# A change to a kernel

A Trainium2 kernel in Tile for eight cores. Each change is traced through the code before it is run; then its result is given, and at the end why.

## The inputs

From the reference program:

~~~python
kernel_name = 'mk_sandwich_d1_jaxref_r8_ef7f6a'
~~~

The reference program's inputs, by name, type and shape, before any split over the cores:

~~~text
L0_attn_hidden_states: bfloat16 [2, 2048, 256]
L0_attn_Wqkv: bfloat16 [4096, 256]
L0_attn_bqkv: bfloat16 [4096]
L0_attn_Wz: bfloat16 [2048, 256]
L0_attn_bz: bfloat16 [2048]
L0_attn_Wb: bfloat16 [16, 256]
L0_attn_bb: bfloat16 [16]
L0_attn_Wa: bfloat16 [16, 256]
L0_attn_ba: bfloat16 [16]
L0_attn_conv_w: bfloat16 [4096, 4]
L0_attn_conv_b: bfloat16 [4096]
L0_attn_dt_bias: bfloat16 [16]
L0_attn_A_log: bfloat16 [16]
L0_attn_norm_w: bfloat16 [128]
L0_attn_Wout: bfloat16 [256, 2048]
L0_attn_bout: bfloat16 [256]
L0_ffn_sw1: bfloat16 [128, 256]
L0_ffn_swg: bfloat16 [128, 256]
L0_ffn_sw2: bfloat16 [256, 128]
L0_ffn_rw1: bfloat16 [16, 128, 64]
L0_ffn_rwg: bfloat16 [16, 128, 64]
L0_ffn_rw2: bfloat16 [16, 64, 128]
L0_ffn_Wg: bfloat16 [16, 256]
L0_ffn_Wdown: bfloat16 [64, 256]
L0_ffn_Wup: bfloat16 [256, 64]
L0_ffn_biases: bfloat16 [16]
~~~

## The kernel

This version passes the check below. Parts that the changes do not touch are left out, as marked.

~~~python
import numpy as np
import concourse.bass as bass
from concourse import mybir
DT = mybir.dt
F32, F16, BF16 = DT.float32, DT.float16, DT.bfloat16
AF = mybir.ActivationFunctionType
ALU = mybir.AluOpType
AX = mybir.AxisListType
GROUPS = [list(range(8))]
NC = 16
G4 = ("core_b", "hbm")
def input_shard_spec():
    return {
        "L0_attn_Wz": (G4, None),
        "L0_attn_bz": (G4,),
        "L0_attn_Wb": (G4, None),
        "L0_attn_bb": (G4,),
        "L0_attn_Wa": (G4, None),
        "L0_attn_ba": (G4,),
        "L0_attn_dt_bias": (G4,),
        "L0_attn_A_log": (G4,),
        "L0_attn_Wout": (None, G4),
    }
def _table():
    p = np.arange(128)[:, None]
    f = np.arange(128)[None, :]
    ident = (p == f).astype(np.float32)
    mneg = np.where(f < p, -30000.0, 0.0).astype(np.float32)
    f32 = np.arange(32)[None, :]
    nst = np.where(f32 > p % 32, -1.0, 0.0).astype(np.float32)
    i32 = (f32 == p % 32).astype(np.float32)
    sel = np.zeros((128, 8, 128), np.float32)
    for q in range(8):
        sel[2 * q, q, :64] = 1.0
        sel[2 * q + 1, q, 64:] = 1.0
    r = p % 32
    hd = p // 32
    one = r * 0 + 1
    cols = [
        -1.0 * np.isin(r, (1, 2, 4, 5, 17, 18)),
        -1.0 * np.isin(r, (2, 5, 18)),
        -1.0 * (r < 3) + np.isin(r, (16, 17, 18)),
        1.0 * np.isin(r, (3, 4, 5)),
        1.0 * (r < 16),
        1.0 - 2.0 * (p < 4),
    ]
    cols += [1.0 * np.isin(r, (3, 4, 5)) * (hd == h) for h in range(4)]
    cols += [1.0 * np.isin(r, (0, 1, 2, 16, 17, 18)) * (hd == h) for h in range(4)]
    cols = [c.astype(np.float32) for c in cols]
    ex = np.zeros((128, 128), np.float32)
    for h in range(4):
        ex[h, 32 * h:32 * h + 16] = 1.0
        ex[4 + h, 32 * h + 16:32 * h + 32] = -1.0
    return np.ascontiguousarray(
        np.concatenate([ident] + cols + [nst, i32, ex, mneg, sel.reshape(128, 1024)], axis=1)
    )
def kernel(tc, ins, outs):
    nc = tc.nc
    A = {k[len("L0_attn_"):]: v for k, v in ins.items() if k.startswith("L0_attn_")}
    Fi = {k[len("L0_ffn_"):]: v for k, v in ins.items() if k.startswith("L0_ffn_")}
    out = outs[0]
    V, S, PE, P, SY = nc.vector, nc.scalar, nc.tensor, nc.gpsimd, nc.sync
    pid = nc.partition_id()
    g = pid % 4
    brow = (pid // 4) * 2048
    tbl = _table()
    table = nc.inline_tensor(tbl, name="ctable")
    ab = np.zeros((2, 128, 2, 128), np.float32)
    for b in range(2):
        ab[b, :, b, :] = np.eye(128)
    abt = nc.inline_tensor(ab.reshape(256, 256), name="abtable")
    from contextlib import ExitStack
    es = ExitStack()
    with es:
        cp = es.enter_context(tc.sbuf_pool(name="const", bufs=1))
        ps = es.enter_context(tc.psum_pool(name="ps", bufs=1))
        def ptile0(tag, shape, dtype=F32):
            bufs = 1
            return ps.tile(shape, dtype, name="ps" + tag, tag=tag, bufs=bufs)
        ptile = ptile0
        rot = [0]
        def rtile(shape, dtype=F32):
            rot[0] += 1
            return ptile0("CDFO"[rot[0] % 4], shape, dtype)
        cnt = [0]
        def evac(o, i):
            cnt[0] += 1
            if cnt[0] % 2:
                V.tensor_copy(o, i)
            else:
                S.activation(o, i, AF.Copy)
        B4 = [128, 4, 128]
        id16 = cp.tile([128, 128], F16, name="id16")
        idb = cp.tile([128, 128], BF16, name="idb")
        mneg = cp.tile(B4, F16, name="mneg")
        nst = cp.tile([128, 32], F16, name="nst")
        i32 = cp.tile([128, 32], F16, name="i32")
        ones_b = cp.tile([128, 128], BF16, name="ones_b")
        ones_h = cp.tile([128, 128], F16, name="ones_h")
        sel16 = cp.tile([16, 8, 128], F16, name="sel16")
        epst = cp.tile([128, 4], F32, name="epst")
        mhalf = cp.tile([128, 4], F32, name="mhalf")
        V.memset(epst[:, 0:1], 1e-5)
        V.memset(epst[:, 1:2], 1e-6)
        V.memset(epst[:, 2:3], 1.0)
        V.memset(mhalf[:], -0.5)
        V.memset(ones_b[:], 1.0)
        V.memset(ones_h[:], 1.0)
        bp = es.enter_context(tc.sbuf_pool(name="big", bufs=1))
        qk = bp.tile([128, 4, 2048], F16, name="qk")
        Kt = bp.tile([128, NC, 2, 128], F16, name="Kt")
        hT = bp.tile([128, 2, 4 + 2048], F16, name="hT")
        WTv = bp.tile([128, 2, 4, 512], F16, name="WTv")
        WzT = bp.tile([128, 2, 512], F16, name="WzT")
        gcol = bp.tile([128, NC, 4], F32, name="gcol")
        ecol = bp.tile([128, NC, 4], F16, name="ecol")
        gend = bp.tile([128, 4, NC], F32, name="gend")
        WoT = bp.tile([128, 4, 256], F16, name="WoT")
        nqe = bp.tile([128, NC, 2], F32, name="nqe")
        rw1T = bp.tile([128, 8, 128], BF16, name="rw1T")
        rwgT = bp.tile([128, 8, 128], BF16, name="rwgT")
        rw2T = bp.tile([128, 8, 128], BF16, name="rw2T")
        sw1T = bp.tile([128, 2, 128], BF16, name="sw1T")
        swgT = bp.tile([128, 2, 128], BF16, name="swgT")
        sw2T = bp.tile([128, 256], BF16, name="sw2T")
        WgT = bp.tile([128, 2, 16], BF16, name="WgT")
        WdT = bp.tile([128, 2, 128], BF16, name="WdT")
        WupT = bp.tile([128, 256], BF16, name="WupT")
        idAB = bp.tile([128, 2, 128], F16, name="idAB")
        xo = bp.tile([128, 4, 256], BF16, name="xo")
        boutr = bp.tile([1, 256], BF16, name="boutr")
        bias_b = bp.tile([128, 16], BF16, name="bias_b")
        with tc.sbuf_pool(name="p1", bufs=1, side="right") as p1, tc.sbuf_pool(name="p1w", bufs=2, side="right") as pw2:
            WTq = p1.tile([128, 2, 4, 512], F16, name="WTq")
            scol = p1.tile([128, 1], F32, name="scol")
            WabT = p1.tile([128, 2, 128], F16, name="WabT")
            idt = p1.tile([128, 334], F32, name="idt")
            idf = idt[:, 0:128]
            mcol = [idt[:, 128 + i:129 + i] for i in range(14)]
            set6 = S.preload_act_table_set("natural_log_exp_and_others")
            with tc.sbuf_pool(name="p0", bufs=1) as p0, tc.sbuf_pool(name="p0w", bufs=3) as pw:
                xb = p0.tile([128, NC, 256], BF16, name="xb")
                xflat = A["hidden_states"][:, :, :].rearrange("b s d -> (b s) d")
                for i in range(4):
                    if i == 1:
                        SY.dma_start(out=idt[:], in_=table[:, 0:334])
                    SY.dma_start(
                        out=xb[:, 4 * i:4 * i + 4, :],
                        in_=xflat[bass.ds(brow + 512 * i, 512), :].rearrange("(c p) d -> p c d", p=128),
                    )
                W8 = p0.tile([8, 256], BF16, name="W8")
                c8 = p0.tile([8, 3], BF16, name="c8")
                Wn = p0.tile([128, 12, 256], BF16, name="Wn")
                cw = p0.tile([128, 8, 4], BF16, name="cw")
                cb = p0.tile([128, 8], BF16, name="cb")
                bq = p0.tile([128, 12], BF16, name="bq")
# ... lines 157 to 162 left out
                for (o, n, base, mul) in ((0, 2, 0, 256), (2, 2, 1024, 256), (4, 4, 2048, 512)):
                    rows = bass.ds(g * mul + base, n * 128)
                    SY.dma_start(out=Wn[:, o:o + n, :], in_=A["Wqkv"][rows, :].rearrange("(c p) d -> p c d", p=128))
                    P.dma_start(out=cw[:, o:o + n, :], in_=A["conv_w"][rows, :].rearrange("(c p) d -> p c d", p=128))
                    P.dma_start(out=cb[:, o:o + n], in_=A["conv_b"][rows].rearrange("(c p) -> p c", p=128))
                    P.dma_start(out=bq[:, o:o + n], in_=A["bqkv"][rows].rearrange("(c p) -> p c", p=128))
                P.dma_start(out=bq[:, 8:12], in_=A["bz"][:].rearrange("(c p) -> p c", p=128))
                SY.dma_start(out=Wn[:, 8:12, :], in_=A["Wz"][:, :].rearrange("(c p) d -> p c d", p=128))
                tab = p0.tile([128, 128], F32, name="tab")
                tabs = p0.tile([16, 1024], F32, name="tabs")
                SY.dma_start(out=tab[:], in_=table[:, 334:462])
                SY.dma_start(out=tabs[:], in_=table[0:16, 462:1486])
                Wo = p0.tile([128, 2, 512], BF16, name="Wo")
                SY.dma_start(out=Wo[:], in_=A["Wout"][:, :].rearrange("(c p) d -> p c d", p=128))
                nw = p0.tile([128, 1], BF16, name="nw")
                SY.dma_start(out=nw[:], in_=A["norm_w"][:].unsqueeze(1))
                f1 = p0.tile([128, 16, 64], BF16, name="f1")
                fg = p0.tile([128, 16, 64], BF16, name="fg")
                f2 = p0.tile([128, 8, 128], BF16, name="f2")
                SY.dma_start(out=f1[:], in_=Fi["rw1"][:, :, :].rearrange("e h l -> h e l"))
                SY.dma_start(out=fg[:], in_=Fi["rwg"][:, :, :].rearrange("e h l -> h e l"))
                SY.dma_start(out=f2[:], in_=Fi["rw2"][:, :, :].rearrange("(q e) l h -> (e l) q h", e=2))
                s1 = p0.tile([128, 256], BF16, name="s1")
                sg = p0.tile([128, 256], BF16, name="sg")
                s2 = p0.tile([128, 2, 128], BF16, name="s2")
                wg = p0.tile([16, 256], BF16, name="wg")
                wd = p0.tile([128, 256], BF16, name="wd")
                wu = p0.tile([128, 2, 2, 64], BF16, name="wu")
                SY.dma_start(out=s1[:], in_=Fi["sw1"][:, :])
                SY.dma_start(out=sg[:], in_=Fi["swg"][:, :])
                SY.dma_start(out=s2[:], in_=Fi["sw2"][:, :].rearrange("(c p) d -> p c d", p=128))
                SY.dma_start(out=wg[:], in_=Fi["Wg"][:, :])
                SY.dma_start(out=wd[0:64, :], in_=Fi["Wdown"][:, :])
                SY.dma_start(out=wd[64:128, :], in_=Fi["Wdown"][:, :])
                for i in range(2):
                    SY.dma_start(out=wu[:, :, i, :], in_=Fi["Wup"][:, :].rearrange("(c p) d -> p c d", p=128))
                SY.dma_start(out=boutr[:], in_=A["bout"][:].unsqueeze(0))
                SY.dma_start(out=bias_b[:], in_=Fi["biases"][:].unsqueeze(0).to_broadcast([128, 16]))
                abf = p0.tile([128, 2, 128], F32, name="abf")
                SY.dma_start(out=abf[:], in_=abt[bass.ds((pid // 4) * 128, 128), :].rearrange("p (a b) -> p a b", a=2))
                SY.dma_start(out=xo[:], in_=xflat[bass.ds(brow + g * 128, 1664), :].rearrange("(r q) d -> q r d", q=128)[:, 0:13:4, :])
                V.tensor_copy(id16[:], idf)
                msel = p1.tile([128, 4], BF16, name="msel")
                V.tensor_copy(msel[:], idt[:, 134:138])
                V.memset(hT[:, :, 0:4], 0.0)
                mv = p0.tile([128, NC, 2], F32, name="mv")
                rs = p0.tile([128, NC], F32, name="rs")
                nb = p0.tile([128, NC], F32, name="nb")
                for i in range(4):
                    for c in range(4 * i, 4 * i + 4):
                        st = pw.tile([128, 6], F32, name="st")
# ... lines 214 to 221 left out
                    for c in range(4 * i, 4 * i + 4):
                        h = pw.tile([128, 256], F16, name="h")
                        if c % 2:
                            S.activation(h[:], xb[:, c, :], AF.Identity, scale=rs[:, c:c + 1], bias=nb[:, c:c + 1])
                        else:
                            V.tensor_scalar(h[:], xb[:, c, :], rs[:, c:c + 1], nb[:, c:c + 1], ALU.mult, ALU.add)
                        for hf in range(2):
# ... lines 229 to 232 left out
                ex16 = p0.tile([8, 128], F16, name="ex16")
                V.tensor_copy(ex16[:], exf)
                r8 = p0.tile([8, 4], F32, name="r8")
                junk8 = p0.tile([8, 256], BF16, name="junk8")
                S.activation(junk8[:], W8[:], AF.Copy, accum_out=r8[:, 0:1])
                V.tensor_tensor(r8[:, 1:2], c8[:, 0:1], c8[:, 1:2], ALU.add)
                V.tensor_tensor(r8[:, 1:2], r8[:, 1:2], r8[:, 0:1], ALU.subtract)
                V.tensor_scalar(r8[:, 1:2], r8[:, 1:2], 1.0 / 256, None, ALU.mult)
                W8t = p0.tile([8, 256], F16, name="W8t")
# ... lines 242 to 244 left out
                pt = ptile("C", [128, 4, 128])
# ... lines 246 to 250 left out
                Lb = p1.tile([128, 2048], BF16, name="Lb")
                Rb = p1.tile([128, 4, 2048], BF16, name="Rb")
                rmask = p1.tile([128, 512], F32, name="rmask")
# ... lines 254 to 256 left out
                rsw = p0.tile([128, 12], F32, name="rsw")
                cbf = p0.tile([128, 8], F32, name="cbf")
                Wt = p0.tile([128, 12, 256], F16, name="Wt")
                def wprep(ct0):
                    cs = slice(ct0, ct0 + 4)
                    for ct in range(ct0, ct0 + 4):
                        junk = pw.tile([128, 256], BF16, name="junk")
                        S.activation(junk[:], Wn[:, ct, :], AF.Copy, accum_out=rsw[:, ct:ct + 1])
                    V.tensor_tensor(rsw[:, cs], bq[:, cs], rsw[:, cs], ALU.subtract)
                    V.tensor_scalar(rsw[:, cs], rsw[:, cs], 1.0 / 256, None, ALU.mult)
                    for ct in range(ct0, ct0 + 4):
# ... lines 268 to 276 left out
                    for ct in range(ct0, ct0 + 4):
                        dg = pw.tile(B4, F16, name="dg")
                        P.tensor_tensor(dg[:], id16[:].unsqueeze(1).to_broadcast(B4), cw[:, ct, :].unsqueeze(2).to_broadcast(B4), ALU.mult)
                        db = pw.tile([128, 128], F16, name="db")
                        V.tensor_scalar(db[:], id16[:], cbf[:, ct:ct + 1], None, ALU.mult)
                        for hf in range(2):
                            pt = rtile(B4)
                            PE.matmul(pt[:], Wt[:, ct, 128 * hf:128 * hf + 128], dg[:], start=True, stop=False, skip_group_check=True)
                            PE.matmul(pt[:, 3, :], ones_h[:], db[:], start=False, stop=True, skip_group_check=True)
                            dst = WTq if ct < 4 else WTv
                            evac(dst[:, hf, :, 128 * (ct % 4):128 * (ct % 4) + 128], pt[:])
                wprep(0)
                gts = []
                for hv in range(4):
                    GA = pw2.tile([128, 512], F32, name="GA", bufs=4)
                    sp = pw2.tile([128, 512], F32, name="sp", bufs=4)
                    t0 = 4 + 512 * hv
                    pg = ptile("DF"[hv % 2], [128, 512])
                    for hf in range(2):
                        PE.matmul(pg[:], WabT[:, hf, :], hT[:, hf, t0:t0 + 512], start=hf == 0, stop=hf == 1)
                    S.activation(sp[:], pg[:], AF.Abs)
                    V.tensor_scalar(GA[:], pg[:], 0.0, None, ALU.max)
                    S.activation(sp[:], sp[:], AF.Exp, scale=-1.0)
                    lastg = S.activation(sp[:], sp[:], AF.Ln, bias=epst[:, 2:3])
                    gts.append((GA, sp))
                def qkproj(tt, ct):
                    rot[0] += 1
                    pq = ptile("B%d" % (rot[0] % 3), [128, 512])
                    n = 0
                    for k in range(4):
                        for hf in range(2):
                            o = 4 + 512 * tt + k - 3
                            PE.matmul(pq[:], WTq[:, hf, k, 128 * ct:128 * ct + 128], hT[:, hf, o:o + 512], start=n == 0, stop=n == 7)
                            n += 1
                    return S.activation(qk[:, ct, 512 * tt:512 * tt + 512], pq[:], AF.Silu)
                def knorm(tt):
                    tsl = slice(512 * tt, 512 * tt + 512)
                    sq = pw2.tile([128, 2, 512], BF16, name="sq")
                    V.tensor_tensor(sq[:], qk[:, 2:4, tsl], qk[:, 2:4, tsl], ALU.mult)
                    pn = ptile("A", [128, 4, 2])
                    for c in range(4):
                        for kh in range(2):
                            PE.matmul(pn[:, c, kh:kh + 1], sq[:, kh, 128 * c:128 * c + 128], ones_b[:, 0:1], start=True, stop=True)
                    nk = pw2.tile([128, 4, 2], F32, name="nk")
                    V.tensor_scalar(nk[:], pn[:], 1e-6, None, ALU.add)
                    rk = pw2.tile([128, 4, 2], F16, name="rk")
                    P.tensor_tensor(rk[:], nk[:], mhalf[:, 0:1].unsqueeze(2).to_broadcast([128, 4, 2]), ALU.pow)
                    return rk
                def kscale(tt, rk):
                    tsl = slice(512 * tt, 512 * tt + 512)
                    for kh in range(2):
                        pn = ptile("A", [128, 512])
                        for c in range(4):
                            PE.matmul(pn[:, 128 * c:128 * c + 128], rk[:, c, kh:kh + 1].to_broadcast([128, 128]), id16[:], start=True, stop=True)
                        V.tensor_tensor(qk[:, 2 + kh, tsl], qk[:, 2 + kh, tsl], pn[:], ALU.mult)
                def ktr(tt):
                    for c in range(4 * tt, 4 * tt + 4, 2):
                        pt = ptile("A", B4, F16)
                        for i in range(4):
                            PE.transpose(pt[:, i, :], qk[:, 2 + i % 2, 128 * (c + i // 2):128 * (c + i // 2) + 128], id16[:])
                        S.activation(Kt[:, c:c + 2, :, :].rearrange("p a b d -> p (a b) d"), pt[:], AF.Copy)
                def qnorm(tt):
                    tsl = slice(512 * tt, 512 * tt + 512)
                    sq = pw2.tile([128, 2, 512], BF16, name="sq")
                    S.activation(sq[:], qk[:, 0:2, tsl], AF.Square)
                    pn = ptile("A", [128, 4, 2])
                    for c in range(4):
                        for kh in range(2):
                            PE.matmul(pn[:, c, kh:kh + 1], sq[:, kh, 128 * c:128 * c + 128], ones_b[:, 0:1], start=True, stop=True)
                    V.tensor_scalar(nqe[:, 4 * tt:4 * tt + 4, :], pn[:], 1e-6, 16 * 1.28e-4, ALU.add, ALU.mult)
                with tc.issue_after(lastg.ins):
                    rks = []
                    for tt in range(5):
                        qkproj(tt % 4, 2 if tt < 4 else 0)
                        mid = qkproj(tt % 4, 3 if tt < 4 else 1)
                        if tt < 4:
                            rks.append(knorm(tt))
                        if tt:
                            with tc.issue_after(mid.ins):
                                kscale(tt - 1, rks[tt - 1])
                    for tt in range(1, 4):
# ... lines 358 to 365 left out
                pce = ptile("A", [128, 2, 64])
                pc = pce[:, 0, :].rearrange("p (a b) -> p a b", b=4)
                pe = pce[:, 1, :].rearrange("p (a b) -> p a b", a=4)
                for hv in range(4):
# ... lines 370 to 374 left out
                    Sr = pw2.tile([128, 512], BF16, name="Sr")
                    tb = pw2.tile([128, 512], BF16, name="tb")
# ... lines 377 to 382 left out
                    for h in range(4):
                        (V if h < 3 else P).tensor_scalar(Rb[:, h, hsl], Sr[:], mcol[6 + h], mcol[10 + h], ALU.mult, ALU.add)
                    for c in range(4):
                        PE.matmul(pc[:, 4 * hv + c, :], Sr[:, 128 * c:128 * c + 128], msel[:], start=True, stop=True)
# ... lines 387 to 394 left out
                nwf = p0.tile([128, 1], F32, name="nwf")
# ... lines 396 to 401 left out
                def tr_group(dst, srcs, kk=128):
                    pt = rtile([128, 4, 128], BF16)
                    for i, s in enumerate(srcs):
                        PE.transpose(pt[0:kk, i, 0:s.shape[0]], s, idb[0:s.shape[0], 0:s.shape[0]])
                    return pt
                for src, dst in ((f1, rw1T), (fg, rwgT)):
                    for q in range(2):
                        pt = tr_group(None, [src[:, 2 * j:2 * j + 2, :].rearrange("p a b -> p (a b)") for j in range(4 * q, 4 * q + 4)])
# ... lines 410 to 425 left out
            PA = p3.tile([128, NC, 4, 2, 128], F16, name="PA")
            part2 = p3.tile([128, 4, 8, 256], F16, name="part2")
            XTs = [p3.tile([128, 8, 128], F16, name="XT%d" % i) for i in range(4)]
            N1s = [p3.tile([64, 8, 64], F16, name="N1%d" % i) for i in range(3)]
# ... lines 430 to 433 left out
            Vts, Zts, Xs, Wns, Dls, tqs = {}, {}, {}, {}, {}, {}
            done = set()
            def inv(p):
                c0 = 2 * p
# ... lines 438 to 440 left out
                XT, N1 = XTs[p % 4], N1s[p % 3]
                ip = p3w if p % 3 < 2 else w2
                BT = ip.tile(X8, F16, name="BT" + iv)
                for i in range(4):
                    r = slice(32 * i, 32 * i + 32)
                    P.tensor_tensor(
                        BT[r, :, :].rearrange("p (a b) s -> p a b s", a=2), PA[r, c0:c0 + 2, :, 1, r],
                        nst[r, :].unsqueeze(1).unsqueeze(1).to_broadcast([32, 2, 4, 32]), ALU.mult)
                YX = ip.tile([128, 2, 8, 32], F16, name="YX" + iv)
                P.tensor_tensor(YX[:, 1, :, :], BT[:], i32[:].unsqueeze(1).to_broadcast(X8), ALU.add)
                Bk = ip.tile(X8, F16, name="Bk" + iv)
# ... lines 452 to 459 left out
                Bk = ip.tile(X8, F16, name="Bk" + iv)
                V.transpose(Bk[:].rearrange("p a b -> p (a b)"), YX[:, 0, :, :].rearrange("p a b -> p (a b)"))
                yield
                for rnd in range(3):
# ... lines 464 to 468 left out
                    YX2 = ip.tile([128, 2, 8, 32], F16, name="YX" + iv)
                    S.activation(YX2[:, 0, :, :], pb[:, 0, :, :], AF.Copy)
                    Bk = ip.tile(X8, F16, name="Bk" + iv)
                    V.transpose(Bk[:].rearrange("p a b -> p (a b)"), YX2[:, 0, :, :].rearrange("p a b -> p (a b)"))
                    V.tensor_tensor(YX2[:, 1, :, :], pb[:, 1, :, :], YX[:, 1, :, :], ALU.add)
                    YX = YX2
# ... lines 475 to 480 left out
                X5 = ip.tile(X8, F16, name="X5" + iv)
                V.tensor_tensor(X5[:], pb[:], YX[:, 1, :, :], ALU.add)
                T3 = ip.tile(X8, F16, name="T3" + iv)
# ... lines 484 to 492 left out
                for e, (c, h) in enumerate(e8):
                    for b in (0, 64):
                        PE.matmul(pm[b + 32:b + 64, e, :], PA[b:b + 32, c, h, 1, b + 32:b + 64], T3[b:b + 32, e, :], start=True, stop=True, tile_position=(b, b + 32))
                Mt = ip.tile(X8, F16, name="Mt" + iv)
                for b in (32, 96):
# ... lines 498 to 509 left out
                for e, (c, h) in enumerate(e8):
                    PE.matmul(pl[64:128, e, :], PA[0:64, c, h, 1, 64:128], N1[:, e, :], start=True, stop=True, tile_position=(0, 64))
                M2 = ip.tile([128, 8, 64], F16, name="M2" + iv, bufs=1)
                S.activation(M2[64:128, :, :], pl[64:128, :, :], AF.Copy)
# ... lines 514 to 518 left out
                for j in range(2):
                    c = c0 + j
                    Kb = Kt[:, c, :, :].unsqueeze(2).to_broadcast([128, 2, 2, 128])
                    Kg = p3w.tile([128, 2, 2, 128], F16, name="Kg")
# ... lines 523 to 526 left out
                    Wns[c] = p3w.tile(B4, F16, name="Wneg", bufs=5)
                    S.activation(Wns[c][:], pw_[:], AF.Copy, scale=-1.0)
                    Xs[c] = XT[:, 4 * j:4 * j + 4, :]
                    done.add(("inv", c))
                    yield
            def invs(p0_):
                while p0_ == 2 and "w2" not in done:
                    yield
                for p in range(p0_, 8, 3):
                    while p >= 4 and ("st", 2 * (p - 4) + 1) not in done:
                        yield
                    yield from inv(p)
            early = [invs(0), invs(1), invs(2)]
            with tc.issue_after(lasts.ins):
                lds = S.preload_act_table_set("natural_log_exp_and_others")
            with tc.issue_after(lds.ins):
                S.activation(gcol[:], pc, AF.Exp)
                S.activation(gend[:], pe, AF.Exp)
                for tt in range(4):
                    for c in range(4 * tt, 4 * tt + 4):
# ... lines 547 to 550 left out
                        pd = ptile("DF"[c % 2], B4)
                        PE.matmul(pd[:].rearrange("p a b -> p (a b)"), id16[:], mneg[:].rearrange("p a b -> p (a b)"), start=True, stop=False, skip_group_check=True)
                        PE.matmul(pd[:], Lb[:, ts_], Rb[:, :, ts_], start=False, stop=True, skip_group_check=True)
                        E = pw2.tile(B4, F16, name="E", bufs=3)
                        laste = S.activation(E[:], pd[:], AF.Exp)
                        V.tensor_copy(ecol[:, c, :], E[:, :, 127])
                        gs = pw2.tile([128, 2, 2, 128], F16, name="gs")
                        S.activation(gs[:], gr[:], AF.Copy)
                        for kh in range(2):
                            V.tensor_tensor(
                                PA[:, c, 2 * kh:2 * kh + 2, :, :],
                                gs[:, kh, :, :].unsqueeze(1).to_broadcast([128, 2, 2, 128]),
                                E[:, 2 * kh:2 * kh + 2, :].unsqueeze(2).to_broadcast([128, 2, 2, 128]),
                                ALU.mult,
                            )
                        for e in range(2):
                            if c >= 2 + 2 * e:
                                next(early[e])
        done.add("w2")
        w2 = es.enter_context(tc.sbuf_pool(name="w2", bufs=2, side="right", reuse_waits="tile"))
        w3 = es.enter_context(tc.sbuf_pool(name="w3", bufs=5, side="right", reuse_waits="tile"))
        fp = es.enter_context(tc.sbuf_pool(name="ffn", bufs=1, side="right", reuse_waits="tile"))
        fw = es.enter_context(tc.sbuf_pool(name="ffw", bufs=2, side="right", reuse_waits="tile"))
        def proj():
            for c in range(NC):
                while c >= 5 and ("out", c - 5) not in done:
                    yield
                with tc.issue_after(laste.ins):
                    pv = ptile("A", [128, 512])
# ... lines 580 to 585 left out
                    Vts[c] = w3.tile([128, 512], F16, name="Vt")
                    S.activation(Vts[c][:], pv[:], AF.Silu)
                    yield
                    pz = ptile("A", [128, 512])
                    for hf in range(2):
                        PE.matmul(pz[:], hT[:, hf, 4 + 128 * c:132 + 128 * c], WzT[:, hf, :], start=hf == 0, stop=hf == 1)
                    Zts[c] = w3.tile([128, 512], F16, name="Zt")
                    S.activation(Zts[c][:], pz[:], AF.Silu)
                done.add(("proj", c))
                yield
        def states():
            state = None
            for c in range(NC):
                while ("inv", c) not in done or ("proj", c) not in done:
                    yield
                while c >= 2 and ("o", c - 2) not in done:
                    yield
                ts_ = slice(128 * c, 128 * c + 128)
                X, Wn_ = Xs[c], Wns[c]
                Kb = Kt[:, c, :, :].unsqueeze(2).to_broadcast([128, 2, 2, 128])
                Kd = w2.tile([128, 2, 2, 128], F16, name="Kd")
                P.tensor_tensor(Kd[:], Kb, ecol[:, c, :].rearrange("p (a b) -> p a b", a=2).unsqueeze(3).to_broadcast([128, 2, 2, 128]), ALU.mult)
                pdl = ptile("C", B4)
                for h in range(4):
                    PE.matmul(pdl[:, h, :], X[:, h, :], Vts[c][:, 128 * h:128 * h + 128], start=h == 0, stop=state is None, skip_group_check=True)
                if state is not None:
                    for h in range(4):
                        PE.matmul(pdl[:, h, :], Wn_[:, h, :], state[:, h, :], start=False, stop=True, skip_group_check=True)
                Dl = w2.tile(B4, F16, name="Dl")
                S.activation(Dl[:], pdl[:], AF.Copy)
                tq = None
                if state is not None:
                    pqs = ptile("O", B4)
                    for kh in range(2):
                        PE.matmul(pqs[:, 2 * kh:2 * kh + 2, :], qk[:, kh, ts_], state[:, 2 * kh:2 * kh + 2, :], start=True, stop=True)
                    tq = w2.tile(B4, F16, name="tq")
                    for h in range(4):
                        S.activation(tq[:, h, :], pqs[:, h, :], AF.Copy, scale=gcol[:, c, h:h + 1])
                Dls[c], tqs[c] = Dl, tq
                yield
                if c < NC - 1:
                    pS = ptile("C", B4)
                    for h in range(4):
                        PE.matmul(pS[:, h, :], Kd[:, h // 2, h % 2, :], Dl[:, h, :], start=True, stop=True)
                    Sn = w2.tile(B4, F16, name="Sn")
                    if state is None:
                        V.tensor_copy(Sn[:], pS[:])
                    else:
                        for h in range(4):
                            V.scalar_tensor_tensor(Sn[:, h, :], state[:, h, :], gend[:, h, c:c + 1], pS[:, h, :], ALU.mult, ALU.add)
                    state = Sn
                done.add(("st", c))
                yield
        sss = {}
        def outs_():
            for c in range(NC):
                while ("st", c) not in done:
                    yield
                po = ptile("D", B4)
                if tqs[c] is not None:
                    PE.matmul(po[:], id16[:], tqs[c][:], start=True, stop=False, skip_group_check=True)
                for h in range(4):
                    PE.matmul(po[:, h, :], PA[:, c, h, 0, :], Dls[c][:, h, :], start=tqs[c] is None and h == 0, stop=True, skip_group_check=True)
                done.add(("o", c))
                ss = w2.tile([128, 4], F32, name="ss", bufs=3)
                o2 = w2.tile(B4, F16, name="o2", bufs=1)
                for h in range(4):
                    S.activation(o2[:, h, :], po[:, h, :], AF.Square, accum_out=ss[:, h:h + 1])
                V.scalar_tensor_tensor(
                    ss[:].rearrange("p (a b) -> p a b", a=2), ss[:].rearrange("p (a b) -> p a b", a=2), 16.0 / 128,
                    nqe[:, c, :].unsqueeze(2).to_broadcast([128, 2, 2]), ALU.mult, ALU.add)
                P.tensor_tensor(ss[:], ss[:], mhalf[:], ALU.pow)
                sss[c] = ss
                og = w2.tile(B4, F16, name="og")
                V.tensor_tensor(og[:], po[:], Zts[c][:].rearrange("p (h d) -> p h d", h=4), ALU.mult)
                dg = w2.tile(B4, F16, name="dg")
                V.tensor_tensor(dg[:], id16[:].unsqueeze(1).to_broadcast(B4), ss[:].unsqueeze(2).to_broadcast(B4), ALU.mult)
                yield
                pt = ptile("O", B4)
                for h in range(4):
                    PE.matmul(pt[:, h, :], og[:, h, :], dg[:, h, :], start=True, stop=True)
                oT = w2.tile(B4, F16, name="oT")
                S.activation(oT[:], pt[:], AF.Copy)
                yield
                pp = ptile("O", [128, 256])
                for h in range(4):
                    PE.matmul(pp[:], oT[:, h, :], WoT[:, h, :], start=h == 0, stop=h == 3)
                S.activation(part2[:, c // 4, c % 4::4, :], pp[:].unsqueeze(1).to_broadcast([128, 2, 256]), AF.Copy)
                done.add(("out", c))
                yield
        y3 = fp.tile([128, 3, 256], BF16, name="y3")
        def stats(src):
            st = fw.tile([128, 6], F32, name="stf")
            V.bn_stats(st[:], src)
            mvt = fw.tile([128, 2], F32, name="mvt")
            V.bn_aggr(mvt[:], st[:])
            r = fw.tile([128, 1], F32, name="rst")
            P.tensor_scalar(r[:], mvt[:, 1:2], 1e-5, None, ALU.add)
            P.tensor_tensor(r[:], r[:], mhalf[:, 0:1], ALU.pow)
            return mvt[:, 0:1], r[:]
        def ffn(rnd):
            last = rnd == 3
            tags = (
                dict(pa="F", pt="F", pr="F", pxl="F", pg="FF", pf="FF", py="FF", psh="F", pacc="F", pout="F"),
                dict(pa="F", pt="B0", pr="B1", pxl="B2", pg=("F", "F"), pf=("B0", "B1"), py=("B2", "B2"), psh="B0", pacc="B1", pout="F"),
                dict(pa="A", pt="D", pr="O", pxl="C", pg="CC", pf="DO", py=("A", "B0"), psh="B1", pacc="B2", pout="A"),
            )[max(rnd - 1, 0)]
            def ptile(key, shape, dtype=F32, i=0):
                t = tags[key]
                return ptile0(t if t in ("B0", "B1", "B2") else t[i % len(t)], shape, dtype)
            rc = fp.tile([128, 8, 256], F16, name="rc", bufs=2)
            P.tensor_copy(rc[:, 0, 0:1], sss[4 * rnd + 3][:, 0:1])
            with tc.collective(replica_groups=GROUPS, shared_outs=[rc[:]], sems=1) as cc:
                (recv,) = cc.sems
                inc = cc.remote_dma_broadcast_einops(
                    rc[:], part2[:, rnd, :, :], remote_sem=recv, rearrange="R p S f -> S p R f")
                cc.wait_inc(recv, inc, acquire=[rc[:]])
            done.add(("a2a", rnd))
            yield
            pa = ptile("pa", [128, 256])
            for s_ in range(8):
                PE.matmul(pa[:], idAB[:, s_ // 4, :], rc[:, s_, :], start=s_ == 0, stop=False)
            PE.matmul(pa[:], ones_b[0:1, :], boutr[:], start=False, stop=True)
            m, r = stats(pa[:])
            if last:
                ev3 = PA[:, 0:6, :, :, :].rearrange("p a b c d -> p (a b c d)").bitcast(BF16).rearrange("p (r f) -> p r f", r=8)
                gather(ev3, y3[:].rearrange("p a d -> p (a d)"), r)
                for b in range(2):
                    for k in range(3):
                        SY.dma_start(
                            out=out[b, 512 * k:512 * k + 512, :].rearrange("(r p) d -> p r d", p=128),
                            in_=ev3[:, 4 * b:4 * b + 4, 256 * k:256 * k + 256])
            x1 = fw.tile([128, 256], F32, name="x1")
            V.tensor_scalar(x1[:], pa[:], m, r, ALU.subtract, ALU.mult)
            V.tensor_tensor(x1[:], x1[:], xo[:, rnd, :], ALU.add)
            yield
            m, r = stats(x1[:])
            x2 = fw.tile([128, 256], F16, name="x2")
            V.tensor_scalar(x2[:], x1[:], m, r, ALU.subtract, ALU.mult)
            pt = ptile("pt", [128, 2, 128], F16)
            for hf in range(2):
                PE.transpose(pt[:, hf, :], x2[:, 128 * hf:128 * hf + 128], id16[:])
            xT = fw.tile([128, 2, 128], F16, name="xT")
            V.tensor_copy(xT[:], pt[:])
            yield
            pr = ptile("pr", [128, 16])
            for hf in range(2):
                PE.matmul(pr[:], xT[:, hf, :], WgT[:, hf, :], start=hf == 0, stop=hf == 1)
            pr_s = fw.tile([128, 16], F32, name="pr_s")
            tiny = fw.tile([128, 16], F32, name="tiny")
            S.activation(tiny[:], pr[:], AF.Square)
            V.tensor_scalar(tiny[:], tiny[:], 0.0, 1e-6, ALU.is_equal, ALU.mult)
            V.tensor_tensor(pr_s[:], tiny[:], pr[:], ALU.add)
            pb = fw.tile([128, 16], F32, name="pb")
            S.activation(pb[:], pr_s[:], AF.Silu)
            pxl = ptile("pxl", [128, 128])
            for hf in range(2):
                PE.matmul(pxl[:], WdT[:, hf, :], xT[:, hf, :], start=hf == 0, stop=hf == 1)
            xl = fw.tile([128, 128], F16, name="xl")
            S.activation(xl[:], pxl[:], AF.Copy)
            yws = []
            def experts(qh):
                ehs = []
                for j in range(2):
                    js = slice(64 * j, 64 * j + 64)
                    pg = ptile("pg", B4, i=j)
                    for q in range(4):
                        PE.matmul(pg[:, q, :], rwgT[js, 4 * qh + q, :], xl[js, :], start=True, stop=True)
                    er = fw.tile(B4, F16, name="er", bufs=2)
                    S.activation(er[:], pg[:], AF.Relu)
                    pf_ = ptile("pf", B4, i=j)
                    for q in range(4):
                        PE.matmul(pf_[:, q, :], rw1T[js, 4 * qh + q, :], xl[js, :], start=True, stop=True)
                    eh = fw.tile(B4, F16, name="eh", bufs=1)
                    V.tensor_tensor(eh[:], pf_[:], er[:], ALU.mult)
                    eh2 = fw.tile(B4, F16, name="eh2", bufs=4)
                    V.tensor_tensor(eh2[:], eh[:], er[:], ALU.mult)
                    ehs.append(eh2)
                yield
                py = ptile("py", [128, 2, 4, 64], i=qh)
                for j in range(2):
                    for q in range(4):
                        PE.matmul(py[:, j, q, :], ehs[j][:, q, :], rw2T[:, 4 * qh + q, 64 * j:64 * j + 64], start=True, stop=True)
                yws.append(py)
            def weigh(qh):
                yw = fw.tile([128, 2, 4, 64], F16, name="yw", bufs=2)
                V.tensor_tensor(
                    yw[:], yws[qh][:],
                    wt[:, 8 * qh:8 * qh + 8].rearrange("p (q j) -> p j q", j=2).unsqueeze(3).to_broadcast([128, 2, 4, 64]),
                    ALU.mult)
                yws[qh] = yw
            V.reciprocal(pr_s[:], pr_s[:])
            V.tensor_tensor(pb[:], pb[:], pr_s[:], ALU.mult)
            sel = fw.tile([128, 16], F32, name="sel")
            V.tensor_tensor(sel[:], pb[:], bias_b[:], ALU.add)
            rep = fw.tile([128, 16], F32, name="rep")
            m8 = fw.tile([128, 8], F32, name="m8")
            V.max(m8[:], sel[:])
            V.match_replace(rep[:], m8[:], sel[:], -1e30)
            V.tensor_tensor(rep[:], rep[:], sel[:], ALU.is_lt)
            V.tensor_tensor(pb[:], pb[:], rep[:], ALU.mult)
            sm = fw.tile([128, 1], F32, name="sm")
            V.tensor_reduce(sm[:], pb[:], AX.X, ALU.add)
            V.reciprocal(sm[:], sm[:])
            wt = fw.tile([128, 16], F32, name="wt")
            V.tensor_scalar(wt[:], pb[:], sm[:], 2.5, ALU.mult, ALU.mult)
            yield
            yield from experts(0)
            weigh(0)
            yield
            psh = ptile("psh", [128, 2, 128])
            for i, wT_ in enumerate((sw1T, swgT)):
                for hf in range(2):
                    PE.matmul(psh[:, i, :], wT_[:, hf, :], xT[:, hf, :], start=hf == 0, stop=hf == 1)
            shr = fw.tile([128, 128], F16, name="shr")
            S.activation(shr[:], psh[:, 1, :], AF.Relu)
            shh = fw.tile([128, 128], F16, name="shh")
            V.tensor_tensor(shh[:], psh[:, 0, :], shr[:], ALU.mult)
            V.tensor_tensor(shh[:], shh[:], shr[:], ALU.mult)
            yield
            yield from experts(1)
            weigh(1)
            yield
            pacc = ptile("pacc", [128, 128])
            n = 0
            for yw in yws:
                for j in range(2):
                    for q in range(0, 4, 2):
                        PE.matmul(pacc[:], yw[:, j, q:q + 2, :], id16[:], start=n == 0, stop=n == 7)
                        n += 1
            acc = fw.tile([128, 128], F16, name="acc")
            V.tensor_copy(acc[:], pacc[:])
            pf = ptile("pout", [128, 256])
            PE.matmul(pf[:], shh[:], sw2T[:], start=True, stop=False)
            PE.matmul(pf[:], acc[:], WupT[:], start=False, stop=True)
            m, r = stats(pf[:])
            yo = fw.tile([128, 256], F32, name="yo")
            V.tensor_scalar(yo[:], pf[:], m, r, ALU.subtract, ALU.mult)
            if not last:
                V.tensor_tensor(y3[:, rnd, :], yo[:], x1[:], ALU.add)
                return
            y = fw.tile([128, 256], BF16, name="y")
            V.tensor_tensor(y[:], yo[:], x1[:], ALU.add)
            ev = PA[:, 6:8, :, :, :].rearrange("p a b c d -> p (a b c d)").bitcast(BF16).rearrange("p (r f) -> p r f", r=8)
            gather(ev, y[:], r)
            for b in range(2):
                (SY, S)[b].dma_start(
                    out=out[b, 512 * rnd:512 * rnd + 512, :].rearrange("(r p) d -> p r d", p=128),
                    in_=ev[:, 4 * b:4 * b + 4, :])
        def gather(ev, src, after):
            P.tensor_copy(ev[:, 0, 0:1], after)
            with tc.collective(replica_groups=GROUPS, shared_outs=[ev], sems=1) as cc:
                (recv,) = cc.sems
                inc = cc.remote_dma_broadcast_einops(ev, src, remote_sem=recv, repeat="R p f -> S p R f")
                cc.wait_inc(recv, inc, acquire=[ev])
        def ffns(r0):
            for r in range(r0, 4, 2):
                while ("out", 4 * r + 3) not in done or (r > 1 and ("ffn", r - 2) not in done) or (r > 0 and ("a2a", r - 1) not in done):
                    yield
                yield from ffn(r)
                done.add(("ffn", r))
                yield
        gens = [states(), outs_(), early[0], early[1], early[2], proj(), ffns(0), ffns(1)]
        n_it = 0
        while gens:
            n_it += 1
            assert n_it < 2000
            for gg in list(gens):
                if next(gg, 0) == 0:
                    gens.remove(gg)
~~~

## The check

Each version is built for the chip and then run in the instruction-level simulator with its race detector on. The run must end, and the outputs must be finite and agree with the reference within bounds. A version can fail by a data race, a semaphore race, a deadlock, NaN or inf, wrong values, a read of memory that it has not written, or a refusal by the build. The simulator fills memory that was never written with NaN and refuses most reads of bytes that still belong to an earlier tile. Tile gives a tile its slot at its first write; tiles of one tag take their slots in the order in which the code first writes them, while other ready work may be reordered; a deadlock over slots is found when the kernel is built.

## Change 1, to the kernel above

~~~diff
--- before.py
+++ after.py
@@ -69,7 +69,7 @@
     for b in range(2):
         ab[b, :, b, :] = np.eye(128)
     abt = nc.inline_tensor(ab.reshape(256, 256), name="abtable")
-    from contextlib import ExitStack
+    from contextlib import ExitStack, nullcontext
     es = ExitStack()
     with es:
         cp = es.enter_context(tc.sbuf_pool(name="const", bufs=1))
@@ -683,12 +683,13 @@
             P.tensor_scalar(r[:], mvt[:, 1:2], 1e-5, None, ALU.add)
             P.tensor_tensor(r[:], r[:], mhalf[:, 0:1], ALU.pow)
             return mvt[:, 0:1], r[:]
+        pas = {}
         def ffn(rnd):
             last = rnd == 3
             tags = (
                 dict(pa="F", pt="F", pr="F", pxl="F", pg="FF", pf="FF", py="FF", psh="F", pacc="F", pout="F"),
                 dict(pa="F", pt="B0", pr="B1", pxl="B2", pg=("F", "F"), pf=("B0", "B1"), py=("B2", "B2"), psh="B0", pacc="B1", pout="F"),
-                dict(pa="A", pt="D", pr="O", pxl="C", pg="CC", pf="DO", py=("A", "B0"), psh="B1", pacc="B2", pout="A"),
+                dict(pa="A", pt="D", pr="O", pxl="C", pg="CC", pf="DO", py="AO", psh="A", pacc="D", pout="A"),
             )[max(rnd - 1, 0)]
             def ptile(key, shape, dtype=F32, i=0):
                 t = tags[key]
@@ -705,8 +706,14 @@
             pa = ptile("pa", [128, 256])
             for s_ in range(8):
                 PE.matmul(pa[:], idAB[:, s_ // 4, :], rc[:, s_, :], start=s_ == 0, stop=False)
-            PE.matmul(pa[:], ones_b[0:1, :], boutr[:], start=False, stop=True)
+            pas[rnd] = PE.matmul(pa[:], ones_b[0:1, :], boutr[:], start=False, stop=True)
+            done.add(("pa", rnd))
             m, r = stats(pa[:])
+            x1 = fw.tile([128, 256], F32, name="x1")
+            V.tensor_scalar(x1[:], pa[:], m, r, ALU.subtract, ALU.mult)
+            V.tensor_tensor(x1[:], x1[:], xo[:, rnd, :], ALU.add)
+            yield
+            m, r = stats(x1[:])
             if last:
                 ev3 = PA[:, 0:6, :, :, :].rearrange("p a b c d -> p (a b c d)").bitcast(BF16).rearrange("p (r f) -> p r f", r=8)
                 gather(ev3, y3[:].rearrange("p a d -> p (a d)"), r)
@@ -715,11 +722,6 @@
                         SY.dma_start(
                             out=out[b, 512 * k:512 * k + 512, :].rearrange("(r p) d -> p r d", p=128),
                             in_=ev3[:, 4 * b:4 * b + 4, 256 * k:256 * k + 256])
-            x1 = fw.tile([128, 256], F32, name="x1")
-            V.tensor_scalar(x1[:], pa[:], m, r, ALU.subtract, ALU.mult)
-            V.tensor_tensor(x1[:], x1[:], xo[:, rnd, :], ALU.add)
-            yield
-            m, r = stats(x1[:])
             x2 = fw.tile([128, 256], F16, name="x2")
             V.tensor_scalar(x2[:], x1[:], m, r, ALU.subtract, ALU.mult)
             pt = ptile("pt", [128, 2, 128], F16)
@@ -749,8 +751,9 @@
                 for j in range(2):
                     js = slice(64 * j, 64 * j + 64)
                     pg = ptile("pg", B4, i=j)
-                    for q in range(4):
-                        PE.matmul(pg[:, q, :], rwgT[js, 4 * qh + q, :], xl[js, :], start=True, stop=True)
+                    with tc.issue_after(pas[3].ins) if rnd == 2 and qh == 1 else nullcontext():
+                        for q in range(4):
+                            PE.matmul(pg[:, q, :], rwgT[js, 4 * qh + q, :], xl[js, :], start=True, stop=True)
                     er = fw.tile(B4, F16, name="er", bufs=2)
                     S.activation(er[:], pg[:], AF.Relu)
                     pf_ = ptile("pf", B4, i=j)
@@ -803,6 +806,8 @@
             V.tensor_tensor(shh[:], psh[:, 0, :], shr[:], ALU.mult)
             V.tensor_tensor(shh[:], shh[:], shr[:], ALU.mult)
             yield
+            while rnd == 2 and ("pa", 3) not in done:
+                yield
             yield from experts(1)
             weigh(1)
             yield
~~~

### Trace

1. Hunks in diff order.
- `nullcontext` is imported; no memory.
- `pas = {}` is a new Python dict, filled per round with an instruction.
- The tag dict for round 3 changes: `py` from ("A","B0") to "AO", `psh` from "B1" to "A", `pacc` from "B2" to "D" (PSUM tags, bufs=1).
- `pas[rnd]` keeps the last `pa` matmul; `done.add(("pa", rnd))` marks it.
- The `x1` block, a `yield` and `stats(x1[:])` move ahead of `if last:`, so `gather(ev3, y3...)` comes later and its `after` operand is the second `r`.
- The old place of the `x1` block is removed.
- In `experts`, the `pg` matmuls of round 2, qh 1, are traced under `tc.issue_after(pas[3].ins)`.
- Before `experts(1)`, round 2 yields while `("pa", 3) not in done`.

2. Import and `nullcontext()`: with `rnd == 2 and qh == 1` false, the else branch gives an empty context, and `pas[3]` is not evaluated. With it true, the new gate has already required ("pa", 3), which is added on the line after `pas[3] = ...`. So there is no KeyError.

3. Tags in round 3 (index max(3-1,0)=2). Uses by bank tag in code order:
- A: pa, py(0), psh, pout.
- D: pt, pf j=0 (qh 0), pf j=0 (qh 1), pacc.
- O: pr, pf j=1 (qh 0), pf j=1 (qh 1), py(1).
- C: pxl, then pg four times.

Does a holder outlive the first write of the next? pa is last read by `V.tensor_scalar(x1[:], pa[:], ...)`, before py(0). py(0) is read by `weigh(0)`, directly after `yield from experts(0)` and before psh. psh is last read by the first `shh` multiply, before pout. On O, pf j=1 is read by `eh` before the yield that precedes py(1). On D, pacc comes after the last `eh`. Every reader is traced before the next writer, so no slot cycle arises inside round 3.

4. Round 2 against round 3 by tag: round 2 (index 1) uses F, B0, B1, B2; round 3 now uses A, C, D, O only. The two sets are disjoint, which matters because round 2 is now held back halfway. `proj`, `states` and `outs_` also use A, C, D, O, but round 3 starts only when `("out", 15)` is done, which needs ("st", 15) and ("proj", 15). Their tiles on those tags are all traced by then.

5. Could the gate hang the tracing loop or the chip? Round 3 needs ("out", 15), ("ffn", 1) and ("a2a", 2). ("a2a", 2) is added before round 2's first yield; ("ffn", 1) comes from ffns(1) itself; ("out", 15) comes from `outs_`, which does not wait on ffn. So ("pa", 3) is eventually added. On the chip, round 2's second-half pg matmuls wait for `pas[3]`, which needs rc of round 3, built from part2[:, 3]; none of that needs round 2's second half. rc has bufs=2, so round 3 takes round 1's slot, whose readers (the pa matmuls of round 1) do not involve round 2. No cycle shows.

6. The fw pool, bufs=2: x1 of round 2 lives until its `y3` addition; x1 of round 3 takes round 1's slot, and round 1 is finished by `("ffn", 1)`. `er`, `eh2`, `yw` of both rounds share slots. The first batches of round 3 come after round 2's `experts(1)` tiles are first written, as step 7 shows, and `eh2` with bufs=4 holds two per half. The shh tile has two slots, one per round. This closes as far as the printed lines go.

7. The moved gather. It reads `y3[:]` whole: [128, 3, 256], slices 0, 1, 2. Who writes slice 2? Only `V.tensor_tensor(y3[:, rnd, :], yo[:], x1[:], ALU.add)` with rnd = 2, at the end of round 2's `ffn`. Is that traced before the gather? `gens` places ffns(0), which runs rounds 0 and 2, before ffns(1), which runs 1 and 3. ffns' own condition for r = 3 does not ask for ("ffn", 2). Let k be the pass over `gens` in which ffns(1) traces round 3's pa.
- Pass k: ffns(0) resumes in `while rnd == 2 and ("pa", 3) not in done`, at best, and yields. ffns(1) then traces pa, adds ("pa", 3), traces x1 and yields.
- Pass k+1: ffns(0) leaves the gate and runs `experts(1)` for j = 0, 1 up to the `yield` after `ehs.append(eh2)`. ffns(1) resumes: `m, r = stats(x1[:])`, then `gather(ev3, y3[:]...)`.
- Pass k+2: ffns(0) traces py(1) and `weigh(1)`, then yields.
- Pass k+3: ffns(0) traces pacc, pout, yo and at last the write of `y3[:, 2, :]`.

So the gather is traced two passes before slice 2 is written.

8. Can round 2 be past the gate earlier? No: the gate lets it through only once ("pa", 3) is set, and that is set in pass k, after ffns(0)'s turn. If round 2 were slower still, its write would be later yet. The count is therefore the best case.

In the version before, round 2 had no gate, so it could run from ("out", 11) on and finish y3[:, 2, :] while chunks 12 to 15 were still being traced; the new gate removes exactly that lead. Moving the gather one yield later recovers one pass where three are needed.

9. What does the machine do then? Tile derives dependencies from the order in which accesses are traced. The gather's read of slice 2 finds no earlier write in the y3 tile; round 2's later write becomes a write after that read. So `remote_dma_broadcast_einops(ev3, y3...)` sends slice 2 before it exists. y3 comes from `fp`, bufs=1, opened on the right side with `reuse_waits="tile"` after the first-phase pools there, so those bytes may be earlier tiles' remains, or never written. Either way the read is illegal: the simulator refuses bytes still belonging to an earlier tile, and bytes never written hold NaN.

Slices 0 and 1 are safe: ("ffn", 1) is required, and round 2 started after ("ffn", 0).

10. The other operand of the moved gather: `P.tensor_copy(ev[:, 0, 0:1], after)` takes r, a [128,1] SBUF tile just written by `stats`; GpSimd reads SBUF only, and the Trainium skill forbids it just PSUM. ev3 overlays PA[:, 0:6], last read by `outs_` at c = 5, traced long before. Legal.

11. Weighing. The tag moves, the issue edge and the gate itself hold together. The fault is the gather of y3 with slice 2 untraced: certain on every schedule, since it lies in code order. It comes before any wrong output could be compared, so a forbidden read is forecast ahead of NaN in the output.

Verdict before the run: it reads memory that it has not written, or goes out of bounds (chance of passing: 4 in 100).

### Result

The version read memory that it had not written, or went out of bounds.

~~~text
concourse.bass_interp.WorkerFailure: Worker process crashed during simulation: 4 (exit code 1), 6 (exit code 1), 7 (exit code 1), 8 (exit code 1)
Worker 4 raised RuntimeError: Attempt to read data for sbuf tensor y3_1999 (id: 252) accessed memory that's potentially conflicting with
- sq_861 (line 340, id: 145)
(The other workers' errors are in this exception's `raised`, and on stderr.)
~~~

## Trying a fix

Steps 7 to 9 found this fault: the refused read of y3_1999 is the moved gather's, and sq_861 (line 340) is a first-phase tile still owning those bytes. Round 3 must wait for ("ffn", 2); doing so before stats(x1[:]) keeps no statistics tile waiting across round 2's turns.

~~~diff
--- before.py
+++ after.py
@@ -714,4 +714,6 @@
             V.tensor_tensor(x1[:], x1[:], xo[:, rnd, :], ALU.add)
             yield
+            while last and ("ffn", 2) not in done:
+                yield
             m, r = stats(x1[:])
             if last:
~~~

The write of y3[:, 2, :] is now traced before the gather, so Tile makes the send wait for it. Round 2 needs only ("pa", 3), set before the new loop, so the loop ends. Round 3 holds just x1 meanwhile, within two slots, and its PSUM tags are disjoint from round 2's. The remaining risk is a cycle through the issue edge or a fault that the crash hid; neither shows in the printed lines. Chance of passing: 86 in 100.

The patched version passed the check.

The run confirms that the read of `y3` now follows its last write; the patched version was not run on a chip. This cures the fault and keeps the gate, the tags and the issue edge, none of which a run tested alone. It gives up tracing round 3 from `stats(x1[:])` on between round 2's last turns. Moving only the gather to a later point of round 3 would leave that interleaving.

## Why change 1 failed

Tile orders accesses as they are traced, so a read traced before the write that should feed it gets no wait for that write. Before the change no flag guarded slice 2 either: round 2 had no gate and could finish while the last chunks were traced. That lead alone protected the gather.

A chip would be harmed: the send would broadcast stale bytes as rows of the output.

The trace in hindsight. The forecast was right. Step 7 decided it: ffns(1) does not require ("ffn", 2). Step 9's first alternative, bytes still belonging to an earlier tile, is what the message shows; that settles its open choice between old tiles and NaN. Step 6's fw account was closed only "as far as the printed lines go"; the patched version keeps the gate, the tags and the issue edge, which bears out steps 3 to 5 as far as the check goes.

To carry over. When a change delays one of two interleaved generators, list what the other reads from it and check that the last write is still traced before that read. A flag set after that write and required before the read ensures it; one set at an earlier milestone need not.
